# A change to a kernel

A Trainium2 kernel in raw Bass. Each change is traced through the code before it is run; then its result is given, and at the end why.

## The inputs

From the reference program:

~~~python
kernel_name = 'mk_adj_resnorm_d4_adj_r2_2de0ff'
~~~

The reference program's inputs, by name, type and shape:

~~~text
x: float32 [8, 1024, 128]
adj: float32 [1024, 1024]
L0_gnn_W: float32 [128, 128]
L0_gnn_b_lin: float32 [128]
L0_gnn_b: float32 [128]
L1_gnn_W1: float32 [128, 256]
L1_gnn_W2: float32 [256, 512]
L1_gnn_W3: float32 [512, 128]
L2_gnn_W1: float32 [256, 128]
L2_gnn_b1: float32 [256]
L2_gnn_g1: float32 [256]
L2_gnn_be1: float32 [256]
L2_gnn_W2: float32 [128, 256]
L2_gnn_b2: float32 [128]
L2_gnn_g2: float32 [128]
L2_gnn_be2: float32 [128]
L3_gnn_W: float32 [128, 384]
~~~

## The kernel

This version passes the check below. Parts that the changes do not touch are left out, as marked.

~~~python
from contextlib import ExitStack
import concourse.bass as bass
import concourse.mybir as mybir
F32 = mybir.dt.float32
F32R = mybir.dt.float32r
BF16 = mybir.dt.bfloat16
ALU = mybir.AluOpType
ACT = mybir.ActivationFunctionType
AX = mybir.AxisListType
P = 128
NB = 8
N = 1024
NT = N // P
C = 128
BANK = 512
HALVES = N // BANK
# ... lines 17 to 22 left out
class Mem:
    def __init__(self, nc, ctx, tag):
        self.nc, self.ctx, self.tag = nc, ctx, tag
    def sb(self, name, shape, dt=F32):
        return self.ctx.enter_context(self.nc.sbuf_tensor(f"{self.tag}_{name}", shape, dt))
    def ps(self, name, shape, dt=F32):
        return self.ctx.enter_context(self.nc.psum_tensor(f"{self.tag}_{name}", shape, dt))
# ... lines 30 to 33 left out
def setup(nc, x, adj, keep):
    with ExitStack() as ctx:
# ... lines 36 to 46 left out
        def _(sp):
            for t in range(NT):
                sp.dma_start(a_f[:, t, :], adj[t * P:(t + 1) * P, :]).then_inc(adj_in[t], 16)
# ... lines 50 to 52 left out
            sp.wait_ge(x_in, 16 * NB)
        @block.gpsimd
        def _(pool):
            nc.gpsimd.memset(keep.ident[:], 0.0).then_inc(zeroed, 1)
# ... lines 57 to 60 left out
        def _(dve):
            dve.wait_ge(ident_done, 1)
            nc.vector.tensor_copy(keep.ident_b[:], keep.ident[:]).then_inc(ident_cast, 1)
# ... lines 64 to 79 left out
        def _(act):
            for mt in range(NT):
                act.wait_ge(tr_done, mt + 1)
                nc.scalar.copy(keep.a2t[:, mt, :], pt[:, mt % 4, :]).then_inc(ev_done, 1)
class RowNorm:
# ... lines 85 to 97 left out
    def vector(self, nc, dve, y, n, slot):
        for t in range(self.width):
            nc.vector.bn_stats(self.stats[:, slot, t, :], y[:, t, :]).then_inc(self.own, 1)
        for t in range(self.width):
            dve.wait_ge(self.own, n * self.width + t + 1)
            dve.sem_inc(self.passed, 1)
            nc.vector.bn_aggr(self.mv[:, slot, t, :], self.stats[:, slot, t, :]).then_inc(self.mv_ready, 1)
# ... lines 105 to 110 left out
    def pool(self, nc, pool, y, out, n, slot):
# ... lines 112 to 114 left out
        nc.gpsimd.tensor_tensor(self.ve[:, slot, :], var, self.consts[:, 0, :], ALU.add).then_inc(self.pool_own, 1)
        nc.gpsimd.tensor_tensor(y, y, mean[:, :, None].broadcast_to(shape), ALU.subtract).then_inc(self.pool_own, 1)
        pool.wait_ge(self.pool_own, 2 + 3 * n + 2)
        nc.gpsimd.tensor_tensor(self.rstd[:, slot, :], self.ve[:, slot, :], self.consts[:, 1, :], ALU.pow).then_inc(self.pool_own, 1)
        pool.wait_ge(self.pool_own, 2 + 3 * n + 3)
        pool.sem_inc(self.pool_passed, 1)
        nc.gpsimd.tensor_tensor(out, y, self.rstd[:, slot, :, None].broadcast_to(shape), ALU.mult).then_inc(self.normed, 1)
def walk(eng, steps, lead, tail, step):
    def where(b, par, first, last):
        def at(k):
            if k < 0:
                return None if first else (b - 1, 1 - par, k + steps)
            if k >= steps:
                return None if last else (b + 1, 1 - par, k - steps)
            return b, par, k
        return at
    def graph(b, par, first=False, last=False):
        for st in range(steps):
            step(where(b, par, first, last), st)
    for st in range(-lead, 0):
        step(where(0, 0, True, False), st)
    graph(0, 0, first=True)
    with eng.Fori(0, NB // 2 - 1) as r:
        graph(2 * r + 1, 1)
        graph(2 * r + 2, 0)
    graph(NB - 1, 1, last=True)
    for st in range(steps, steps + tail):
        step(where(NB - 1, 1, False, True), st)
def layer0(nc, W, b_lin, b_out, keep):
    PAIRS = NT // 2
    PW = 2 * P
    PREP = 6
    STEPS = NT
    with ExitStack() as ctx:
# ... lines 149 to 162 left out
        rsum, rinv = m.sb("rsum", [P, NT]), m.sb("rinv", [P, NT])
        et = [m.sb(f"et{k}", [P, NT, PW]) for k in range(2)]
        oT = m.sb("oT", [P, 2, PW])
        y = m.sb("y", [P, 2, 2, C])
        norm = RowNorm(m, 2)
        pS = [m.ps(f"pS{k}", [P, HALVES, BANK]) for k in range(2)]
        pE = [m.ps(f"pE{k}", [P, BANK]) for k in range(2)]
        pV = m.ps("pV", [P, 2, PW])
        pX = m.ps("pX", [P, BANK])
        s = {n: m.sem(n) for n in (
            "w_in", "passed", "x_cur", "xb_done", "x_ps", "x_left", "hT_done", "hi_done", "s_ps", "t_done", "u_done", "l_done",
            "e_done", "et_ps0", "et_ps1", "et_done0", "et_done1", "v_ps", "oT_done", "o_ps", "rinv_done", "y_done")}
        CREDIT = {"t_done": 2, "et_ps1": 4, "et_done0": 1, "et_done1": 1, "v_ps": 2, "o_ps": 2, "y_done": 1, "x_left": 1}
        w_in = s["w_in"]
        block = ctx.enter_context(nc.Block())
        def done(eng, name, count):
            eng.wait_ge(s[name], count + CREDIT.get(name, 0))
        def free(eng, name, use):
            eng.wait_ge(s[name], use + 1)
        @block.sync
        def _(sp):
            sp.dma_start(w_f[:], W).then_inc(w_in, 16)
            sp.dma_start(bl[:], b_lin.rearrange("(p o) -> p o", o=1)).then_inc(w_in, 16)
            sp.dma_start(bo[:], b_out.rearrange("(o c) -> o c", o=1).broadcast_to([P, C])).then_inc(w_in, 16)
        @block.tensor
        def _(pe):
            def prepare(b, par, j):
# ... lines 190 to 194 left out
                free(pe, "x_left", b * PREP + j)
                for t in range(4):
                    cols = slice(t * P, (t + 1) * P)
                    if kind == 0:
                        last = nc.tensor.transpose(pX[:, cols], xc[:, (4 * n + t) * P:(4 * n + t + 1) * P], keep.ident[:])
                    elif kind == 2:
                        last = nc.tensor.transpose(pX[:, cols], hT[:, (4 * n + t) * P:(4 * n + t + 1) * P], keep.ident[:])
                if kind == 1:
                    last = nc.tensor.matmul(pX[:], w_f[:], xT[:, n * BANK:(n + 1) * BANK], start=True, stop=True)
                last.then_inc(s["x_ps"], 1)
            def turn(b, par, st):
                pe.wait_ge(s["e_done"], b * STEPS + st + 1)
                for k in range(2):
                    free(pe, f"et_done{k}", b * STEPS + st)
                    for j in range(4):
                        last = nc.tensor.transpose(pE[k][:, j * P:(j + 1) * P], e_s[:, st % 4, (4 * k + j) * P:(4 * k + j + 1) * P],
                                                   keep.ident[:])
                    last.then_inc(s[f"et_ps{k}"], 1)
            def scores(b, par, st):
                if st == 0:
                    done(pe, "x_left", b * PREP + 4)
                free(pe, "t_done", b * STEPS + st)
# ... lines 217 to 222 left out
            def attend(b, par, ib):
                done(pe, "et_done0", b * STEPS + 2 * ib + 2)
                done(pe, "et_done1", b * STEPS + 2 * ib + 2)
                if ib == 0:
                    done(pe, "x_left", b * PREP + PREP)
                free(pe, "y_done", b * PAIRS + ib)
                for j in range(NT):
                    last = nc.tensor.matmul(pV[:, 0, :], h_n[par][:, j, :], et[ib % 2][:, j, :], start=j == 0, stop=j == NT - 1)
                last.then_inc(s["v_ps"], 1)
            def turn_out(b, par, ib):
                pe.wait_ge(s["oT_done"], b * PAIRS + ib + 1)
                for i2 in range(2):
                    last = nc.tensor.transpose(pV[:, 1, i2 * P:(i2 + 1) * P], oT[:, ib % 2, i2 * P:(i2 + 1) * P], keep.ident[:])
                last.then_inc(s["o_ps"], 1)
            def step(at, st):
# ... lines 238 to 241 left out
                if (behind := at(st - 1)) and behind[2] % 2 == 1:
                    attend(behind[0], behind[1], behind[2] // 2)
                if (behind := at(st - 2)) and behind[2] % 2 == 1:
                    turn_out(behind[0], behind[1], behind[2] // 2)
                if 0 <= st < PREP and (later := at(st + STEPS)):
                    prepare(later[0], later[1], st)
            pe.wait_ge(w_in, 48)
            for j in range(PREP):
                prepare(0, 0, j)
            walk(pe, STEPS, 3, 3, step)
        @block.scalar
        def _(act):
            def prepare(b, par, j):
                kind, n = divmod(j, 2)
                part = slice(n * BANK, (n + 1) * BANK)
                act.wait_ge(s["x_ps"], b * PREP + j + 1)
                if kind == 0:
                    nc.scalar.copy(xT[:, part], pX[:]).then_inc(s["x_left"], 1)
                elif kind == 1:
                    nc.scalar.activation(hT[:, part], pX[:], ACT.Identity, bias=bl[:]).then_inc(s["hT_done"], 1)
                    act.wait_ge(s["hT_done"], b * HALVES + n + 1)
                    nc.scalar.copy(hT_hi[par][:, part], hT[:, part]).then_inc(s["hi_done"], 1)
                else:
                    nc.scalar.copy(h_n[par][:, 4 * n:4 * n + 4, :].rearrange("p t c -> p (t c)"), pX[:]).then_inc(s["x_left"], 1)
            def exponential(b, par, st):
                act.wait_ge(s["l_done"], b * STEPS + st + 1)
                nc.scalar.activation(e_s[:, st % 4, :], e_s[:, st % 4, :], ACT.Exp, bias=rmin[:, st:st + 1], scale=-1.0,
                                     accum_out=rsum[:, st:st + 1]).then_inc(s["e_done"], 1)
            def evacuate(b, par, st):
                if st % 2 == 0:
                    free(act, "v_ps", b * PAIRS + st // 2)
                for k in range(2):
                    done(act, f"et_ps{k}", b * STEPS + st + 1)
                    nc.scalar.copy(et[st // 2 % 2][:, 4 * k:4 * k + 4, (st % 2) * P:(st % 2 + 1) * P],
                                   pE[k][:].rearrange("p (j i) -> p j i", i=P)).then_inc(s[f"et_done{k}"], 1)
            def copy_sum(b, par, ib):
                done(act, "v_ps", b * PAIRS + ib + 1)
                free(act, "o_ps", b * PAIRS + ib)
                nc.scalar.copy(oT[:, ib % 2, :], pV[:, 0, :]).then_inc(s["oT_done"], 1)
            def step(at, st):
# ... lines 282 to 285 left out
                if (behind := at(st - 1)) and behind[2] % 2 == 1:
                    copy_sum(behind[0], behind[1], behind[2] // 2)
                if 0 <= st < PREP and (later := at(st + STEPS)):
                    prepare(later[0], later[1], st)
            act.wait_ge(w_in, 48)
            for j in range(PREP):
                prepare(0, 0, j)
            walk(act, STEPS, 1, 1, step)
        @block.gpsimd
        def _(pool):
            for name, n in CREDIT.items():
# ... lines 297 to 300 left out
            def take_x(b, par, first):
                if not first:
                    pool.wait_ge(s["x_ps"], (b - 1) * PREP + 2)
# ... lines 304 to 306 left out
                if not first:
                    free(pool, "y_done", (b - 1) * PAIRS)
                nc.gpsimd.tensor_tensor(xb[:, par], xc[:].rearrange("p (t c) -> p t c", c=C),
                                        bo[:, None, :].broadcast_to([P, NT, C]), ALU.add).then_inc(s["xb_done"], 1)
            def step(at, st):
                if st == 0 and (later := at(STEPS)):
                    take_x(later[0], later[1], False)
                if (behind := at(st - 3)) and behind[2] % 2 == 1:
                    b, par, ib = behind[0], behind[1], behind[2] // 2
                    norm.pool(nc, pool, y[:, ib % 2], keep.x_all[:, bass.ds(b * BC + ib * PW, PW)].rearrange("p (t c) -> p t c", c=C),
                              b * PAIRS + ib, ib % 2)
            take_x(0, 0, True)
            walk(pool, STEPS, 0, 3, step)
        @block.vector
        def _(dve):
            def prepare(b, par, j):
                kind, n = divmod(j, 2)
                if kind == 1:
                    part = slice(n * BANK, (n + 1) * BANK)
                    dve.wait_ge(s["hi_done"], b * HALVES + n + 1)
                    nc.vector.tensor_tensor(hT_lo[par][:, part], hT[:, part], as_f32(hT_hi[par][:, part]), ALU.subtract)\
                        .then_inc(s["x_left"], 1)
            def masked(b, par, st):
                done(dve, "s_ps", b * STEPS + st + 1)
                nc.vector.tensor_tensor(t_s[:, st % 4, :], pS[st % 2][:].rearrange("p a b -> p (a b)"), keep.neg_a[:, st, :],
                                        ALU.mult).then_inc(s["t_done"], 1)
            def no_edge(b, par, st):
                done(dve, "t_done", b * STEPS + st + 1)
                free(dve, "et_ps1", b * STEPS + st)
                nc.vector.tensor_scalar(e_s[:, st % 4, :], t_s[:, st % 4, :], 0.0, -NEG, ALU.is_equal, ALU.mult).then_inc(s["u_done"], 1)
            def row_min(b, par, st):
                dve.wait_ge(s["u_done"], b * STEPS + st + 1)
                dve.sem_inc(s["passed"], 1)
                nc.vector.tensor_tensor_reduce(out=e_s[:, st % 4, :], in0=e_s[:, st % 4, :], in1=t_s[:, st % 4, :],
                                               scale=1.0, scalar=3e38, op0=ALU.add, op1=ALU.min,
                                               accum_out=rmin[:, st:st + 1]).then_inc(s["l_done"], 1)
            def finish(b, par, ib):
                two = slice(2 * ib, 2 * ib + 2)
                nc.vector.reciprocal(rinv[:, two], rsum[:, two]).then_inc(s["rinv_done"], 1)
                dve.wait_ge(s["rinv_done"], b * PAIRS + ib + 1)
                done(dve, "o_ps", b * PAIRS + ib + 1)
                if ib == 0:
                    dve.wait_ge(s["xb_done"], b + 1)
                norm.wait_slot(dve, b * PAIRS + ib)
                for i2 in range(2):
                    t = 2 * ib + i2
                    last = nc.vector.scalar_tensor_tensor(out=y[:, ib % 2, i2, :], in0=pV[:, 1, i2 * P:(i2 + 1) * P],
                                                          scalar=rinv[:, t:t + 1], in1=xb[:, par, t, :], op0=ALU.mult, op1=ALU.add)
                last.then_inc(s["y_done"], 1)
                done(dve, "y_done", b * PAIRS + ib + 1)
                norm.vector(nc, dve, y[:, ib % 2], b * PAIRS + ib, ib % 2)
            def step(at, st):
# ... lines 359 to 364 left out
                if (behind := at(st - 2)) and behind[2] % 2 == 1:
                    finish(behind[0], behind[1], behind[2] // 2)
                if 0 <= st < PREP and (later := at(st + STEPS)):
                    prepare(later[0], later[1], st)
            for j in range(PREP):
                prepare(0, 0, j)
            walk(dve, STEPS, 3, 3, step)
class Order:
    def __init__(self, jobs):
        self.jobs = jobs
        self.index = {j: n for n, (j, _) in enumerate(jobs)}
        self.trip = {"p": len(jobs), "a": sum("a" in e for _, e in jobs), "d": sum("d" in e for _, e in jobs)}
    def bank(self, job):
        return self.index[job] % 8
    def count(self, who, job):
        n = self.index[job] + 1
        return n if who == "p" else sum(who in e for _, e in self.jobs[:n])
    def before(self, job, back=8):
        n = self.index[job] - back
# ... lines 384 to 389 left out
def layer1(nc, W1, W2, W3, keep):
# ... lines 391 to 412 left out
    with ExitStack() as ctx:
# ... lines 414 to 424 left out
        ps = [m.ps(f"ps{k}", [P, BANK]) for k in range(8)]
# ... lines 426 to 428 left out
        def bank(job):
            return ps[order.bank(job)]
        @block.sync
        def _(sp):
            sp.dma_start(w1_f[:], W1).then_inc(s["w_in"], 16)
            sp.dma_start(w2_f[:].rearrange("p (k h) -> p k h", h=H2), W2.rearrange("(k p) h -> p k h", p=P)).then_inc(s["w_in"], 16)
            sp.dma_start(w3[:], W3.rearrange("(k p) h -> p k h", p=P)).then_inc(s["w_in"], 16)
        @block.tensor
        def _(pe):
            pe.wait_ge(s["w_split"], 4)
            with pe.Fori(0, NB // G) as r:
# ... lines 440 to 445 left out
                def free(job):
                    before = order.before(job)
                    if before:
                        emptied(before[0])
                def over_nodes(job, g, col, n):
                    free(job)
# ... lines 452 to 458 left out
                def h2(g, n):
                    for q in range(B2):
                        job = ("h2", g, n, q)
                        free(job)
# ... lines 463 to 468 left out
                def s3(g, n):
                    job = ("s3", g, n)
                    free(job)
# ... lines 472 to 482 left out
                for g in range(G):
                    for n in range(NT // 2):
                        job = ("h1", g, n)
                        free(job)
# ... lines 487 to 511 left out
                for g in range(G):
                    for n in range(HALVES):
                        job = ("o", g, n)
                        free(job)
                        emptied(("z", g, n))
                        for t in range(4):
                            last = nc.tensor.transpose(bank(job)[:, t * P:(t + 1) * P], zt[:, g, n, t * P:(t + 1) * P], keep.ident[:])
                        last.then_inc(filled, 1)
        @block.scalar
        def _(act):
            with act.Fori(0, NB // G) as r:
# ... lines 523 to 543 left out
        def _(pool):
            norm.pool_init(nc, pool)
            with pool.Fori(0, NB // G) as r:
# ... lines 547 to 551 left out
        def _(dve):
            dve.wait_ge(s["w_in"], 48)
            split_weights(nc, dve, ((w1_f[:], w1_hi[:], w1_lo[:]), (w2_f[:], w2_hi[:], w2_lo[:])), s["w_split"])
            with dve.Fori(0, NB // G) as r:
# ... lines 556 to 592 left out
def layer2_graph(nc, W1, W2, keep, l2):
    with ExitStack() as ctx:
# ... lines 595 to 605 left out
        pt = m.ps("pt", [P, 4, N], BF16)
        pw = m.ps("pw", [P, 2 * H])
        pd = m.ps("pd", [P, HALVES, BANK])
# ... lines 609 to 612 left out
        def _(sp):
            sp.dma_start(w1[:], W1.rearrange("(k p) d -> p k d", p=P)).then_inc(s["w_in"], 16)
            sp.dma_start(w2[:], W2).then_inc(s["w_in"], 16)
# ... lines 616 to 623 left out
        def _(pe):
# ... lines 625 to 631 left out
            for k in range(KH):
                nc.tensor.transpose(pw[:, k * P:(k + 1) * P], w1[:, k, :], keep.ident[:])
            for k in range(KH):
                last = nc.tensor.transpose(pw[:, H + k * P:H + (k + 1) * P], w2[:, k * P:(k + 1) * P], keep.ident[:])
# ... lines 636 to 642 left out
        def _(act):
# ... lines 644 to 647 left out
            nc.scalar.copy(wt_f[:], pw[:]).then_inc(s["wt_done"], 1)
            act.wait_ge(s["pd_done"], 1)
            nc.scalar.copy(l2.dinv_all[:], pd[:].rearrange("p a b -> p (a b)")).then_inc(s["bc_done"], 1)
        @block.vector
        def _(dve):
            nc.vector.tensor_reduce(rows[:], keep.neg_a[:], axis=AX.X, op=ALU.add).then_inc(s["rows_done"], 1)
            for mt in range(NT):
                dve.wait_ge(s["ev_done"], mt + 1)
                d = keep.a2t[:, mt, mt * P:(mt + 1) * P]
                nc.vector.tensor_tensor(d, as_f32(d), keep.ident[:], ALU.add).then_inc(s["diag_done"], 1)
            dve.wait_ge(s["diag_done"], NT)
            nc.vector.tensor_reduce(cols[:], as_f32(keep.a2t[:]), axis=AX.X, op=ALU.add).then_inc(s["cols_done"], 1)
            for mt in range(NT):
                if mt >= 2:
                    dve.wait_ge(s["dd_done"], mt - 1)
                nc.vector.tensor_tensor_reduce(out=scratch[:, mt % 2, :], in0=as_f32(keep.a2t[:, mt, mt * P:(mt + 1) * P]), in1=keep.ident[:],
                                               scale=1.0, scalar=0.0, op0=ALU.mult, op1=ALU.add,
                                               accum_out=diag[:, mt:mt + 1]).then_inc(s["dd_done"], 1)
# ... lines 666 to 672 left out
            for t in range(NT):
                nc.vector.tensor_scalar(spread[:, t, :], keep.ident[:], l2.dinv[:, t:t + 1], None, ALU.mult).then_inc(s["spread_done"], 1)
            dve.wait_ge(s["wt_done"], 1)
            split_weights(nc, dve, ((wt_f[:, 0:H], l2.w1_hi[:], l2.w1_lo[:]), (wt_f[:, H:2 * H], l2.w2_hi[:], l2.w2_lo[:])), s["w_split"])
def layer2_hidden(nc, b1, keep, l2):
# ... lines 678 to 685 left out
    with ExitStack() as ctx:
# ... lines 687 to 691 left out
        ps = [m.ps(f"ps{k}", [P, BANK]) for k in range(8)]
# ... lines 693 to 695 left out
        def bank(job):
            return ps[order.bank(job)]
        @block.sync
        def _(sp):
            for k in range(KH):
                sp.dma_start(b_s[:, k:k + 1], b1[k * P:(k + 1) * P].rearrange("(p o) -> p o", o=1)).then_inc(s["b_in"], 16)
        @block.tensor
        def _(pe):
            with pe.Fori(0, NB // G) as r:
# ... lines 705 to 730 left out
        def _(act):
            act.wait_ge(s["b_in"], 16 * KH)
            with act.Fori(0, NB // G) as r:
                for job, by in jobs:
                    g, n = job[1], job[-1]
                    part = slice(n * BANK, (n + 1) * BANK)
                    if job[0] == "agg":
                        act.wait_ge(s["agg_done"], r * dp + order.count("d", job))
                        nc.scalar.copy(a_hi[g][:, part], agg[g][:, part]).then_inc(act_out, 1)
# ... lines 740 to 745 left out
        def _(dve):
            with dve.Fori(0, NB // G) as r:
# ... lines 748 to 768 left out
def batch_norm_terms(nc, dve, stats, g, be, t, sems, k, done):
# ... lines 770 to 778 left out
    nc.vector.tensor_tensor(t["shift"][:, k:k + 1], be, t["mean_s"][:, k:k + 1], ALU.subtract).then_inc(done, 1)
# ... lines 780 to 783 left out
def layer2_output(nc, g1, be1, b2, g2, be2, keep, l2):
    KH, H = 2, 2 * P
    with ExitStack() as ctx:
# ... lines 787 to 791 left out
        stats2 = m.sb("stats2", [P, NB * HALVES * 6])
# ... lines 793 to 797 left out
        ps = [m.ps(f"ps{k}", [P, HALVES, BANK]) for k in range(2)]
        pz = [m.ps(f"pz{k}", [P, HALVES, BANK]) for k in range(2)]
        s = {n: m.sem(n) for n in ("w_in", "init", "passed", "own1", "var1", "rstd1", "bn1", "own2", "var2", "rstd2", "bn2", "r_done", "r_hi",
                                   "r_lo", "o_ps", "o_done", "stats", "z_done", "z_ps", "y_done", "normed")}
        oT = l2.hT[:, 0, :]
        block = ctx.enter_context(nc.Block())
        @block.sync
        def _(sp):
            for i, v in enumerate((g1, be1)):
                for k in range(KH):
                    sp.dma_start(gb1[:, i, k:k + 1], v[k * P:(k + 1) * P].rearrange("(p o) -> p o", o=1)).then_inc(s["w_in"], 16)
            for k, v in enumerate((b2, g2, be2)):
                sp.dma_start(gb2[:, k:k + 1], v.rearrange("(p o) -> p o", o=1)).then_inc(s["w_in"], 16)
        @block.gpsimd
        def _(pool):
# ... lines 813 to 821 left out
            with pool.Fori(0, NB // 2) as r:
# ... lines 823 to 828 left out
        def _(pe):
            with pe.Fori(0, NB // 2) as r:
                b = 2 * r
                for g in range(2):
                    pe.wait_ge(s["r_lo"], b + g + 1)
                    for n in range(HALVES):
                        for k in range(KH):
                            for i, (w, v) in enumerate(((l2.w2_hi, r_hi), (l2.w2_hi, r_lo), (l2.w2_lo, r_hi))):
                                last = nc.tensor.matmul(ps[g][:, n, :], w[:, k * P:(k + 1) * P], v[:, g, k, n * BANK:(n + 1) * BANK],
                                                        start=k == 0 and i == 0, stop=k == KH - 1 and i == 2)
                    last.then_inc(s["o_ps"], 1)
            with pe.Fori(0, NB // 2) as r:
                b = 2 * r
                for g in range(2):
                    pe.wait_ge(s["z_done"], b + g + 1)
                    for t in range(NT):
                        last = nc.tensor.transpose(pz[g][:, t // 4, (t % 4) * P:(t % 4 + 1) * P], z[:, g, t * P:(t + 1) * P], keep.ident[:])
                    last.then_inc(s["z_ps"], 1)
        @block.scalar
        def _(act):
            act.wait_ge(s["w_in"], 16 * (2 * KH + 3))
            act.wait_ge(s["bn1"], KH)
            with act.Fori(0, NB // 2) as r:
# ... lines 852 to 856 left out
                for g in range(2):
                    act.wait_ge(s["o_ps"], b + g + 1)
                    act.sem_inc(s["passed"], 1)
                    nc.scalar.activation(oT[:, bass.ds((b + g) * N, N)], flat(ps[g]), ACT.Identity,
                                         bias=gb2[:, 0:1]).then_inc(s["o_done"], 1)
            act.wait_ge(s["bn2"], 1)
            with act.Fori(0, NB // 2) as r:
                b = 2 * r
                for g in range(2):
                    nc.scalar.activation(z[:, g, :], oT[:, bass.ds((b + g) * N, N)], ACT.Identity, bias=t2["shift"][:],
                                         scale=t2["scale"][:]).then_inc(s["z_done"], 1)
                act.wait_ge(s["y_done"], b + 2)
        @block.vector
        def _(dve):
# ... lines 871 to 874 left out
            with dve.Fori(0, NB // 2) as r:
# ... lines 876 to 881 left out
                for g in range(2):
                    dve.wait_ge(s["o_done"], b + g + 1)
                    for n in range(HALVES):
                        nc.vector.bn_stats(stats2[:, bass.ds(((b + g) * HALVES + n) * 6, 6)],
                                           oT[:, bass.ds((b + g) * N + n * BANK, BANK)]).then_inc(s["stats"], 1)
            dve.wait_ge(s["stats"], NB * HALVES)
            batch_norm_terms(nc, dve, stats2[:], gb2[:, 1:2], gb2[:, 2:3], t2, (s["own2"], s["var2"], s["rstd2"]), 0, s["bn2"])
            with dve.Fori(0, NB // 2) as r:
                b = 2 * r
                for g in range(2):
# ... lines 892 to 894 left out
                    nc.vector.tensor_tensor(y[:, g].rearrange("p t c -> p (t c)"), flat(pz[g]), x_g, ALU.add).then_inc(s["y_done"], 1)
                    dve.wait_ge(s["y_done"], b + g + 1)
                    norm.vector(nc, dve, y[:, g], b + g, g)
def layer2(nc, W1, b1, g1, be1, W2, b2, g2, be2, keep):
    H = W1.shape[0]
    with ExitStack() as ctx:
        m = Mem(nc, ctx, "l2")
        l2 = Keep()
        l2.hT = m.sb("hT", [P, H // P, NB * N])
        l2.stats = m.sb("stats", [P, H // P, NB * HALVES * 6])
        l2.dinv, l2.dinv_all = m.sb("dinv", [P, NT]), m.sb("dinv_all", [P, N])
        l2.w1_hi, l2.w1_lo = m.sb("w1_hi", [P, H], F32R), m.sb("w1_lo", [P, H], F32R)
        l2.w2_hi, l2.w2_lo = m.sb("w2_hi", [P, H], F32R), m.sb("w2_lo", [P, H], F32R)
        layer2_graph(nc, W1, W2, keep, l2)
        layer2_hidden(nc, b1, keep, l2)
        layer2_output(nc, g1, be1, b2, g2, be2, keep, l2)
def layer3(nc, W, keep, out):
    NH, HD = 4, 32
    PAIRS = NT // 2
    STEPS = NT * NH
# ... lines 915 to 923 stand in the diff
        w = m.sb("w", [P, 3 * C])
        has_edge = m.sb("has_edge", [P, 3, NT])
        xT = m.sb("xT", [P, N])
        hi_s, lo_s = m.sb("hi_s", [P, N], F32R), m.sb("lo_s", [P, N], F32R)
        k4 = [m.sb(f"k4_{k}", [P, NH, N], F32R) for k in range(2)]
        q4 = m.sb("q4", [P, NH, N], F32R)
# ... lines 930 to 936 stand in the diff
        norm = RowNorm(m, 2)
        pS = [m.ps(f"pS{k}", [P, HALVES, BANK]) for k in range(2)]
        pE = [m.ps(f"pE{k}", [P, BANK]) for k in range(2)]
        pV = m.ps("pV", [P, 2, PW])
        pX = m.ps("pX", [P, BANK])
        s = {n: m.sem(n) for n in (
# ... lines 943 to 949 stand in the diff
        def free(eng, name, use):
            eng.wait_ge(s[name], use + 1)
        @block.sync
        def _(sp):
            sp.dma_start(w[:, 0:2 * C], W[:, 0:2 * C]).then_inc(s["out_done0"], 16)
            sp.dma_start(w[:, 2 * C:3 * C], W[:, 2 * C:3 * C]).then_inc(s["out_done1"], 16)
            def stack_k(b, par):
                done(sp, "x_left", b * NP + ORDER.index((K, 1)) + 1)
                for g in range(4):
                    for h in range(NH):
                        sp.dma_start(as_f32(k4[par][g * HD:(g + 1) * HD, h, :]),
                                     as_f32((hi_s, lo_s)[g % 2][h * HD:(h + 1) * HD, :])).then_inc(s["k_in"], 16)
            def stack_q(b, half):
                part = slice(half * BANK, (half + 1) * BANK)
                for g in range(4):
                    for h in range(NH):
                        sp.dma_start(as_f32(q4[g * HD:(g + 1) * HD, h, part]),
                                     as_f32((hi_s, lo_s)[g // 2][h * HD:(h + 1) * HD, part])).then_inc(s[f"q_in{half}"], 16)
            def store(b, v):
                norm.wait_done(sp, b * PAIRS + v)
                sp.sem_inc(s["sp_passed"], 1)
# ... lines 971 to 981 stand in the diff
                    stack_q(later[0], 0)
                if st == STEPS - 1 and (later := at(st + STEPS)):
                    done(sp, "s_ps", later[0] * STEPS)
                    stack_q(later[0], 1)
            stack_k(0, 0)
# ... lines 987 to 993 stand in the diff
        def _(pool):
            for name, n in CREDIT.items():
                for _ in range(n):
                    pool.sem_inc(s[name], 1)
            norm.pool_init(nc, pool)
            def take_x(b, par, first):
                if not first:
# ... lines 1001 to 1013 stand in the diff
                j = ORDER.index((kind, n))
                if j == 0:
                    pe.wait_ge(s["x_cur"], b + 1)
                free(pe, "x_left", b * NP + j)
                if kind == X:
                    for t in range(4):
                        last = nc.tensor.transpose(pX[:, t * P:(t + 1) * P], v_n[par][:, 4 * n + t, :], keep.ident[:])
                elif kind == V:
                    for t in range(4):
                        at = (4 * n + t) * P
                        last = nc.tensor.matmul(pX[:, t * P:(t + 1) * P], xT[:, at:at + P], w[:, 2 * C:3 * C], start=True, stop=True)
                else:
                    at = C if kind == K else 0
                    last = nc.tensor.matmul(pX[:], w[:, at:at + C], xT[:, n * BANK:(n + 1) * BANK], start=True, stop=True)
                last.then_inc(s["x_ps"], 1)
            def turn(b, par, st):
                pe.wait_ge(s["e_done"], b * STEPS + st + 1)
                for k in range(2):
                    free(pe, f"et_done{k}", b * STEPS + st)
                    for j in range(4):
                        last = nc.tensor.transpose(pE[k][:, j * P:(j + 1) * P], e_s[:, st % 4, (4 * k + j) * P:(4 * k + j + 1) * P],
                                                   keep.ident[:])
                    last.then_inc(s[f"et_ps{k}"], 1)
            def scores(b, par, st):
                ib, h, i2 = st // 8, st % 8 // 2, st % 2
                at = (2 * ib + i2) * P
                free(pe, "l_done", b * STEPS + st)
                if st == 0:
                    pe.wait_ge(s["k_in"], LOADS * (b + 1))
                if st in (0, STEPS // 2):
                    pe.wait_ge(s[f"q_in{2 * st // STEPS}"], LOADS * (b + 1))
                for k in range(HALVES):
# ... lines 1046 to 1064 stand in the diff
            def step(at, st):
                if now := at(st):
# ... lines 1067 to 1083 stand in the diff
                part = slice(n * BANK, (n + 1) * BANK)
                if (kind, n) == (K, 0):
                    if not (isinstance(b, int) and b == 0):
                        act.wait_ge(s["q_in1"], LOADS * b)
                if (kind, n) == (Q, 0):
                    act.wait_ge(s["k_in"], LOADS * (b + 1))
                act.wait_ge(s["x_ps"], b * NP + ORDER.index((kind, n)) + 1)
                if kind == X:
                    nc.scalar.copy(xT[:, part], pX[:]).then_inc(s["x_left"], 1)
                elif kind == V:
                    nc.scalar.copy(v_n[par][:, 4 * n:4 * n + 4, :].rearrange("p t c -> p (t c)"), pX[:]).then_inc(s["x_left"], 1)
                else:
                    nc.scalar.activation(hi_s[:, part], pX[:], ACT.Copy, scale=-SCALE if kind == Q else 1.0).then_inc(s["hi_done"], 1)
# ... lines 1097 to 1103 stand in the diff
                    free(act, "v_ps", b * PAIRS + ib)
                done(act, "et_ps0", b * STEPS + st + 1)
                nc.scalar.copy(et[ib % 2][:, h, 0:4, i2 * P:(i2 + 1) * P], pE[0][:].rearrange("p (j i) -> p j i", i=P))\
                    .then_inc(s["et_done0"], 1)
            def copy_sum(b, par, ib):
                done(act, "v_ps", b * PAIRS + ib + 1)
                free(act, "o_ps", b * PAIRS + ib)
                nc.scalar.copy(oT[:, ib % 2, :], pV[:, 0, :]).then_inc(s["oT_done"], 1)
            def step(at, st):
                if ahead := at(st + 1):
# ... lines 1114 to 1126 stand in the diff
                if kind in (K, Q):
                    part = slice(n * BANK, (n + 1) * BANK)
                    dve.wait_ge(s["hi_done"], b * 4 + 2 * (kind == Q) + n + 1)
                    nc.vector.scalar_tensor_tensor(out=lo_s[:, part], in0=pX[:], scalar=-SCALE if kind == Q else 1.0,
                                                   in1=as_f32(hi_s[:, part]), op0=ALU.mult, op1=ALU.subtract).then_inc(s["x_left"], 1)
            nc.vector.tensor_scalar(keep.neg_a[:], keep.neg_a[:], 0.0, -NO_EDGE, ALU.is_equal, ALU.mult).then_inc(s["penalty"], 1)
            dve.wait_ge(s["penalty"], 1)
            nc.vector.tensor_reduce(has_edge[:, 0, :], keep.neg_a[:], axis=AX.X, op=ALU.min).then_inc(s["any0"], 1)
            dve.wait_ge(s["any0"], 1)
            nc.vector.tensor_scalar(has_edge[:, 0, :], has_edge[:, 0, :], 0.0, None, ALU.is_equal).then_inc(s["any1"], 1)
            dve.wait_ge(s["any1"], 1)
            nc.vector.reciprocal(has_edge[:, 1, :], has_edge[:, 0, :]).then_inc(s["any2"], 1)
            dve.wait_ge(s["any2"], 1)
            nc.vector.tensor_tensor(has_edge[:, 2, :], has_edge[:, 0, :], has_edge[:, 1, :], ALU.mult).then_inc(s["any3"], 1)
            dve.wait_ge(s["any3"], 1)
            def row_min(b, par, st):
                ib, i2 = st // 8, st % 2
                done(dve, "s_ps", b * STEPS + st + 1)
                free(dve, "et_ps1", b * STEPS + st)
                dve.sem_inc(s["passed"], 1)
                nc.vector.tensor_tensor_reduce(out=e_s[:, st % 4, :], in0=pS[st % 2][:].rearrange("p a b -> p (a b)"),
                                               in1=keep.neg_a[:, 2 * ib + i2, :], scale=1.0, scalar=3e38, op0=ALU.add, op1=ALU.min,
                                               accum_out=rmin[:, st:st + 1]).then_inc(s["l_done"], 1)
            def evacuate(b, par, st):
                ib, h, i2 = st // 8, st % 8 // 2, st % 2
                if st % 8 == 0:
                    free(dve, "v_ps", b * PAIRS + ib)
                done(dve, "et_ps1", b * STEPS + st + 1)
                nc.vector.tensor_copy(et[ib % 2][:, h, 4:8, i2 * P:(i2 + 1) * P], pE[1][:].rearrange("p (j i) -> p j i", i=P))\
                    .then_inc(s["et_done1"], 1)
# ... lines 1157 to 1163 stand in the diff
                dve.wait_ge(s["rinv1"], n + 1)
                done(dve, "o_ps", n + 1)
                norm.wait_slot(dve, n)
                dve.wait_ge(s[f"out_done{slot}"], 16 * (b * (PAIRS // 2) + v // 2 + 1))
                for i2 in range(2):
                    nc.vector.tensor_tensor(y[:, slot, i2, :].rearrange("p (h d) -> p h d", d=HD),
                                            pV[:, 1, i2 * P:(i2 + 1) * P].rearrange("p (h d) -> p h d", d=HD),
                                            rinv[:, slot, i2, :, None].broadcast_to([P, NH, HD]), ALU.mult)\
                        .then_inc(s["pV_left" if i2 else "scaled"], 1)
                done(dve, "pV_left", n + 1)
                y_two = y[:, slot].rearrange("p t c -> p (t c)")
                nc.vector.tensor_tensor(y_two, y_two, keep.x_all[:, bass.ds(b * BC + v * PW, PW)], ALU.add).then_inc(s["y_done"], 1)
                dve.wait_ge(s["y_done"], n + 1)
                norm.vector(nc, dve, y[:, slot], n, slot)
            def step(at, st):
                if ahead := at(st + 2):
# ... lines 1180 to 1192 stand in the diff
        m = Mem(nc, ctx, "keep")
        keep = Keep()
        keep.x_all = m.sb("x_all", [P, NB * BC])
        keep.neg_a = m.sb("neg_a", [P, NT, N], BF16)
        keep.ident = m.sb("ident", [P, P])
        keep.ident_b = m.sb("ident_b", [P, P], BF16)
        with ExitStack() as graph:
            keep.a2t = Mem(nc, graph, "graph").sb("a2t", [P, NT, N], F32R)
            setup(nc, x, adj, keep)
            layer0(nc, L0_W, L0_b_lin, L0_b, keep)
            layer1(nc, L1_W1, L1_W2, L1_W3, keep)
            layer2(nc, L2_W1, L2_b1, L2_g1, L2_be1, L2_W2, L2_b2, L2_g2, L2_be2, keep)
        layer3(nc, L3_W, keep, out)
_INS = ["x", "adj", "L0_gnn_W", "L0_gnn_b_lin", "L0_gnn_b", "L1_gnn_W1", "L1_gnn_W2", "L1_gnn_W3", "L2_gnn_W1", "L2_gnn_b1",
        "L2_gnn_g1", "L2_gnn_be1", "L2_gnn_W2", "L2_gnn_b2", "L2_gnn_g2", "L2_gnn_be2", "L3_gnn_W"]
def kernel(**inputs):
    import numpy as np
    import concourse.bacc as bacc
    from concourse.bass_utils import run_bass_kernel_spmd
    nc = bacc.Bacc("TRN2", target_bir_lowering=False, num_devices=1)
# ... lines 1213 to 1217 left out
    args.append(nc.dram_tensor("out_x", (NB, N, C), F32, kind="ExternalOutput").ap())
    graph_layers(nc, *args)
    return run_bass_kernel_spmd(nc, [arrays], core_ids=[0]).results[0]["out_x"]
~~~

## The check

Each version is built for the chip and then run in the instruction-level simulator with its race detector on. The run must end, and the outputs must be finite and agree with the reference within bounds. A version can fail by a data race, a semaphore race, a deadlock, NaN or inf, wrong values, a read of memory that it has not written, or a refusal by the build. The simulator fills memory that was never written with NaN and refuses most reads of bytes that still belong to an earlier tile.

## Change 1, to the kernel above

~~~diff
--- before.py
+++ after.py
@@ -915,9 +915,10 @@
     PW = 2 * P
     SCALE = float(HD) ** -0.5
     X, K, V, Q = range(4)
-    PREP = {1: (X, 0), 2: (X, 1), 9: (K, 0), 10: (K, 1), 12: (V, 0), 13: (V, 1), 20: (Q, 0), 21: (Q, 1)}
+    PREP = {9: (X, 0), 10: (X, 1), 11: (K, 0), 12: (K, 1), 15: (V, 0), 16: (V, 1), 19: (Q, 0), 20: (Q, 1)}
     ORDER = list(PREP.values())
     NP = len(ORDER)
+    ATTEND = {0: [0], 1: [1], 2: [2], 3: [3], 4: [4], 5: [5], 6: [6, 7]}
     LOADS = 16 * 4 * NH
     with ExitStack() as ctx:
         m = Mem(nc, ctx, "l3")
@@ -930,7 +931,7 @@
         v_n = [m.sb(f"v_n{k}", [P, NT, C]) for k in range(2)]
         e_s = m.sb("e_s", [P, 4, N])
         rmin = m.sb("rmin", [P, STEPS])
-        rsum, rinv = m.sb("rsum", [P, 2, 2, NH]), m.sb("rinv", [P, 2, 2, NH])
+        rsum, rinv = m.sb("rsum", [P, PAIRS, 2, NH]), m.sb("rinv", [P, 2, 2, NH])
         et = [m.sb(f"et{k}", [P, NH, NT, PW]) for k in range(2)]
         oT = m.sb("oT", [P, 2, PW])
         y = m.sb("y", [P, 2, 2, C])
@@ -943,7 +944,7 @@
             "passed", "sp_passed", "penalty", "any0", "any1", "any2", "any3", "x_cur", "x_ps", "x_left", "hi_done", "k_in", "q_in0", "q_in1",
             "s_ps", "l_done", "e_done", "et_ps0", "et_ps1", "et_done0", "et_done1", "v_ps", "oT_done", "o_ps",
             "rinv0", "rinv1", "scaled", "pV_left", "y_done", "out_done0", "out_done1")}
-        CREDIT = {"l_done": 2, "et_ps1": 4, "et_done0": 1, "et_done1": 1, "v_ps": 2, "o_ps": 2, "pV_left": 1, "x_left": 1}
+        CREDIT = {"l_done": 2, "et_ps1": 4, "et_done0": 1, "et_done1": 1, "v_ps": 2, "oT_done": 1, "o_ps": 2, "pV_left": 1, "x_left": 1}
         block = ctx.enter_context(nc.Block())
         def done(eng, name, count):
             eng.wait_ge(s[name], count + CREDIT.get(name, 0))
@@ -971,11 +972,11 @@
                 sp.dma_start(out[bass.ds(b, 1), v * PW:(v + 1) * PW, :].rearrange("o (t p) c -> p (o t) c", p=P), y[:, v % 2])\
                     .then_inc(s[f"out_done{v % 2}"], 16)
             def step(at, st):
-                if (behind := at(st - 5)) and behind[2] % 8 == 7:
+                if (behind := at(st - 12)) and behind[2] % 8 == 7:
                     store(behind[0], behind[2] // 8)
-                if st == 11 and (later := at(st + STEPS)):
+                if st == 13 and (later := at(st + STEPS)):
                     stack_k(later[0], later[1])
-                if st == 22 and (later := at(st + STEPS)):
+                if st == 21 and (later := at(st + STEPS)):
                     done(sp, "x_left", later[0] * NP + NP)
                     sp.sem_inc(s["sp_passed"], 1)
                     done(sp, "s_ps", (later[0] - 1) * STEPS + STEPS // 2)
@@ -987,7 +988,7 @@
             done(sp, "x_left", NP)
             stack_q(0, 0)
             stack_q(0, 1)
-            walk(sp, STEPS, 0, 5, step)
+            walk(sp, STEPS, 0, 12, step)
             for k in range(2):
                 sp.wait_ge(s[f"out_done{k}"], 16 * (NB * PAIRS // 2 + 1))
         @block.gpsimd
@@ -1001,13 +1002,13 @@
                     pool.wait_ge(s["v_ps"], (b - 1) * PAIRS + CREDIT["v_ps"])
                 nc.gpsimd.tensor_copy(v_n[par][:].rearrange("p t c -> p (t c)"), keep.x_all[:, bass.ds(b * BC, BC)]).then_inc(s["x_cur"], 1)
             def step(at, st):
-                if st == 0 and (later := at(STEPS)):
+                if st == 8 and (later := at(STEPS)):
                     take_x(later[0], later[1], False)
-                if (behind := at(st - 4)) and behind[2] % 8 == 7:
+                if (behind := at(st - 11)) and behind[2] % 8 == 7:
                     n, v = behind[0] * PAIRS + behind[2] // 8, behind[2] // 8
                     norm.pool(nc, pool, y[:, v % 2], y[:, v % 2], n, v % 2)
             take_x(0, 0, True)
-            walk(pool, STEPS, 0, 4, step)
+            walk(pool, STEPS, 0, 11, step)
         @block.tensor
         def _(pe):
             def prepare(b, par, kind, n):
@@ -1046,19 +1047,22 @@
                     last = nc.tensor.matmul(pS[st % 2][:, k, :], q4[:, h, at:at + P], k4[par][:, h, k * BANK:(k + 1) * BANK],
                                             start=True, stop=True)
                 last.then_inc(s["s_ps"], 1)
-            def attend(b, par, ib):
-                done(pe, "et_done0", b * STEPS + 8 * ib + 8)
-                done(pe, "et_done1", b * STEPS + 8 * ib + 8)
-                if ib == 0:
-                    done(pe, "x_left", b * NP + ORDER.index((V, 1)) + 1)
-                free(pe, "pV_left", b * PAIRS + ib)
-                for j in range(NT):
+            def attend(b, par, ib, tiles):
+                if 0 in tiles:
+                    done(pe, "et_done0", b * STEPS + 8 * ib + 8)
+                    done(pe, "et_done1", b * STEPS + 8 * ib + 8)
+                    if ib == 0:
+                        done(pe, "x_left", b * NP + ORDER.index((V, 1)) + 1)
+                    free(pe, "oT_done", b * PAIRS + ib)
+                for j in tiles:
                     for h in range(NH):
                         last = nc.tensor.matmul(pV[h * HD:(h + 1) * HD, 0, :], v_n[par][:, j, h * HD:(h + 1) * HD],
                                                 et[ib % 2][:, h, j, :], start=j == 0, stop=j == NT - 1)
-                last.then_inc(s["v_ps"], 1)
+                if NT - 1 in tiles:
+                    last.then_inc(s["v_ps"], 1)
             def turn_out(b, par, ib):
-                pe.wait_ge(s["oT_done"], b * PAIRS + ib + 1)
+                done(pe, "oT_done", b * PAIRS + ib + 1)
+                free(pe, "pV_left", b * PAIRS + ib)
                 for i2 in range(2):
                     last = nc.tensor.transpose(pV[:, 1, i2 * P:(i2 + 1) * P], oT[:, ib % 2, i2 * P:(i2 + 1) * P], keep.ident[:])
                 last.then_inc(s["o_ps"], 1)
@@ -1067,17 +1071,17 @@
                     turn(*now)
                 if ahead := at(st + 3):
                     scores(*ahead)
-                if (behind := at(st - 1)) and behind[2] % 8 == 7:
-                    attend(behind[0], behind[1], behind[2] // 8)
-                if (behind := at(st - 3)) and behind[2] % 8 == 7:
+                if (behind := at(st - 9)) and behind[2] % 8 == 7:
                     turn_out(behind[0], behind[1], behind[2] // 8)
+                if (behind := at(st - 8)) and behind[2] % 8 in ATTEND:
+                    attend(behind[0], behind[1], behind[2] // 8, ATTEND[behind[2] % 8])
                 if st in PREP and (later := at(st + STEPS)):
                     prepare(later[0], later[1], *PREP[st])
             pe.wait_ge(s["out_done0"], 16)
             pe.wait_ge(s["out_done1"], 16)
             for kind, n in ORDER:
                 prepare(0, 0, kind, n)
-            walk(pe, STEPS, 3, 4, step)
+            walk(pe, STEPS, 3, 9, step)
         @block.scalar
         def _(act):
             def prepare(b, par, kind, n):
@@ -1097,7 +1101,7 @@
             def exponential(b, par, st):
                 act.wait_ge(s["l_done"], b * STEPS + st + 1 + CREDIT["l_done"])
                 nc.scalar.activation(e_s[:, st % 4, :], e_s[:, st % 4, :], ACT.Exp, bias=rmin[:, st:st + 1], scale=-1.0,
-                                     accum_out=rsum[:, st // 8 % 2, st % 2, st % 8 // 2:st % 8 // 2 + 1]).then_inc(s["e_done"], 1)
+                                     accum_out=rsum[:, st // 8, st % 2, st % 8 // 2:st % 8 // 2 + 1]).then_inc(s["e_done"], 1)
             def evacuate(b, par, st):
                 ib, h, i2 = st // 8, st % 8 // 2, st % 2
                 if st % 8 == 0:
@@ -1114,13 +1118,13 @@
                     exponential(*ahead)
                 if now := at(st):
                     evacuate(*now)
-                if (behind := at(st - 2)) and behind[2] % 8 == 7:
+                if (behind := at(st - 8)) and behind[2] % 8 == 7:
                     copy_sum(behind[0], behind[1], behind[2] // 8)
                 if st in PREP and (later := at(st + STEPS)):
                     prepare(later[0], later[1], *PREP[st])
             for kind, n in ORDER:
                 prepare(0, 0, kind, n)
-            walk(act, STEPS, 1, 2, step)
+            walk(act, STEPS, 1, 8, step)
         @block.vector
         def _(dve):
             def prepare(b, par, kind, n):
@@ -1157,7 +1161,7 @@
             def finish(b, par, v):
                 n, slot = b * PAIRS + v, v % 2
                 two = slice(2 * v, 2 * v + 2)
-                nc.vector.reciprocal(rinv[:, slot], rsum[:, slot]).then_inc(s["rinv0"], 1)
+                nc.vector.reciprocal(rinv[:, slot], rsum[:, v]).then_inc(s["rinv0"], 1)
                 dve.wait_ge(s["rinv0"], n + 1)
                 nc.vector.tensor_tensor(rinv[:, slot], rinv[:, slot], has_edge[:, 2, two, None].broadcast_to([P, 2, NH]), ALU.mult)\
                     .then_inc(s["rinv1"], 1)
@@ -1180,13 +1184,13 @@
                     row_min(*ahead)
                 if now := at(st):
                     evacuate(*now)
-                if (behind := at(st - 3)) and behind[2] % 8 == 7:
+                if (behind := at(st - 10)) and behind[2] % 8 == 7:
                     finish(behind[0], behind[1], behind[2] // 8)
                 if st in PREP and (later := at(st + STEPS)):
                     prepare(later[0], later[1], *PREP[st])
             for kind, n in ORDER:
                 prepare(0, 0, kind, n)
-            walk(dve, STEPS, 2, 4, step)
+            walk(dve, STEPS, 2, 10, step)
 def graph_layers(nc, x, adj, L0_W, L0_b_lin, L0_b, L1_W1, L1_W2, L1_W3, L2_W1, L2_b1, L2_g1, L2_be1, L2_W2, L2_b2, L2_g2, L2_be2,
                  L3_W, out):
     with ExitStack() as ctx:
~~~

### Trace

1. The hunks, all in `layer3` (`STEPS` = 32, `PAIRS` = 4, `NP` = 8; n = 4b + ib numbers the pairs).
- `PREP` steps move; the order of kinds is unchanged. `ATTEND` is new.
- `rsum` grows to `[P, 4, 2, NH]`, 64 bytes more per partition.
- `CREDIT` gains `"oT_done": 1`.
- SP: `store` lags 12, `stack_k` at step 13, first `stack_q` at 21, tail 12.
- Pool: `take_x` at step 8, `norm.pool` lags 11, tail 11.
- PE: `attend` is spread over 7 steps and waits on `oT_done`; the `pV_left` wait moves to `turn_out`; lags 8 and 9; tail 9. Both touch `pV`.
- ACT: `rsum` is indexed by `st // 8`; `copy_sum` lags 8; tail 8.
- DVE: `finish` reads `rsum[:, v]` and lags 10; tail 10.

2. Schedule for pair ib, in step numbers. `attend`: `st - 8 = 8ib + j`, so steps 8ib+8 to 8ib+14, with tiles 6 and 7 and the `v_ps` increment at 8ib+14. `copy_sum` runs at 8ib+15, `turn_out` at 8ib+16, `finish` at 8ib+17, `norm.pool` at 8ib+18, `store` at 8ib+19. The last pair (ib = 3) needs steps 38 and 40 (PE), 39, 41, 42, 43. The tails `range(32, 32 + tail)` end at 40, 39, 41, 42, 43, so each is reached.

3. Layout of `pV`. The shape `[P, 2, PW]` in fp32 is 2 × 256 × 4 = 2048 bytes per partition, the size of one bank. The Trainium skill, "PSUM — Partial Sum Buffer", states that two engines on one bank and quadrant at once collide even on disjoint columns, and that guarding goes by bank, not by address. `pV[:, 0]` and `pV[:, 1]` must therefore be treated as one resource.

4. PE step 16, first graph. `turn_out(0)` comes first in the step. `done(pe, "oT_done", 1)` needs 2: credit 1 plus `copy_sum(0)`. `free(pe, "pV_left", 0)` needs 1, met by the credit. Two transposes write `pV[:, 1]` and raise `o_ps` to 3. Then `attend(ib=1, [0])` follows: `et_done0` and `et_done1` need 17 (evacuations of step 15), and `free(pe, "oT_done", 1)` needs 2, already met. Four matmuls write `pV[h*32:(h+1)*32, 0, :]`, one per quadrant, with `start=True`.

5. Is the byte-level order on `pV[:, 0]` kept? Its reader is `copy_sum(0)`, whose increment both waits of step 4 require. `copy_sum(1)` waits `done(act, "v_ps", 2)` = 4, the last matmul of pair 1. By the Trainium skill, "TensorE: Matmul & The Clock Gate", matmuls finish in program order, so that increment covers the group. The half is ordered both ways.

6. Do the transposes break an open accumulation? A `start` clears the written-bits of the whole bank on the quadrants it writes. The transposes of `turn_out(n)` at 8ib+16 come after the group of pair n closed (8ib+14) and before `start` of pair n+1 in the same step. `turn`, `scores` and `prepare` between the tiles write `pE`, `pS`, `pX`, other tensors. A `start` clears bits, not data, so `pV[:, 1]` keeps its values. The sums stand.

7. Is DVE's read of the bank ordered against the PE's writes? `finish(0)` at DVE step 17 waits `done(dve, "o_ps", 1)` = 3, then reads `pV[:, 1, i2*P:(i2+1)*P]` on all 128 partitions in two `tensor_tensor` instructions, raising `pV_left` to 2. The PE meanwhile issues `attend(1)` at steps 16 to 22 into `pV[:, 0]`. Among the PE waits in those steps:
- `attend` with tiles 1 to 7 has no wait.
- `turn(st)` needs `et_done1 >= st + 1`, DVE's `evacuate(st - 1)`. `finish` stands after `evacuate(17)` in DVE step 17, so `turn(18)` is met before `finish`. Only `turn(19)`, needing `evacuate(18)`, comes after it on the DVE queue.
- `scores(st + 3)` needs `l_done >= st + 4`, credit 2 included, so `row_min(st + 1)`, issued at DVE step st − 1. Again step 19 is the first to follow `finish`.
- `free(pe, "pV_left", 1)` now sits in `turn_out(1)` at step 24.

So tiles 0, 1 and 2 (PE steps 16, 17, 18) carry no wait on the reads. In the other direction, DVE's waits before the reads: `row_min(19)` needs `s_ps` of `scores(19)`, PE step 16, issued before `attend`; `evacuate(17)` needs `et_ps1` of `turn(17)`, which follows tile 0. Tile 0 is thus complete before the reads. Tile 1 (after `turn(17)`) and tile 2 are ordered neither before nor after them. The removed line `free(pe, "pV_left", b * PAIRS + ib)` in `attend` made the PE's writes to this bank wait until `finish(n-1)` had read it. The same gap recurs for every pair up to n = 30; `finish(31)` has no `attend` beside it. This is a PE write against a DVE read on one bank, all four quadrants.

8. ACT against DVE on the bank. `copy_sum(1)` at 23 follows `v_ps` from PE step 22, which follows `turn(22)` and so `evacuate(21)` on DVE, issued after `finish(0)`. `finish(1)` follows `o_ps`, which follows `oT_done`. These two readers stay apart.

9. Deadlock on `v_ps`. ACT's printed `free(act, "v_ps", b*PAIRS + ib)` at step 16 (ib = 2) needs 3: credit 2 plus `attend(0)` from PE step 14. Its guarding condition `st % 8 == 0` is printed, and DVE has the same wait. `et[0]` is released by exactly that increment. At step 24 the need is 4, given at PE step 22. No cycle forms.

10. `rsum`. `finish(0)` reads `rsum[:, 0]` at step 17; with two slots `exponential(16)` would have overwritten it. With four, the next write is `exponential(32)`, behind `l_done` from `row_min(32)`, issued by DVE after `finish(0)`. For v = 3 the read falls at next-graph step 9 and the rewrite is `exponential(24)`. All eight entries per pair are written before the read, ordered through `o_ps`.

11. `take_x` overwrites `v_n[par]` for later graph L. The wait `v_ps >= (L-1)*4 + 2` means all attends of graph L−2, which end at step 6 of graph L−1. Pool reaches it at step 8, before `norm.pool` at step 10; PE's `x_cur` wait is at step 9. Other waits of `take_x` are left out. The printed one holds.

12. SP. `stack_k` at 13 waits for `x_left` of (K,1), PE/ACT/DVE step 12. It overwrites `k4[par]`, last read by graph L−2's scores, earlier on the PE than that `x_ps`. ACT's (Q,0) at 19 needs `k_in`; SP's earlier `store` at step 11 needs `norm.pool` at 10, which needs `finish` at 9. At 21 SP needs (Q,1) from step 20 and `s_ps` of 16 scores. `finish(v)` needs the store of v−2, issued 14 steps earlier. All point backwards in steps.

13. Weighing. The counts, tails and accumulation flags close, with no deadlock or wrong sum found. The fault in step 7 is structural: matmuls of tiles 1 and 2 of `attend(1)` write the bank of `pV` with nothing ordering them against DVE's reads in `finish(0)`, first at steps 17 and 18 of graph 0 in layer 3. The bytes are disjoint, so a report depends on the conflict being tracked by bank or on the accesses overlapping in time; with 31 pairs exposed, it is likely. The forecast is a data race in the form of a PSUM bank conflict on `pV`.

Verdict before the run: it fails with a data race (chance of passing: 17 in 100).

### Result

The version failed with a data race.

~~~text
PsumBankConflict: PSUM bank conflict (core 0): DVE READ(l3_pV) and the earlier PE WRITE(l3_pV) both use PSUM bank 6, partitions 0-31, and nothing orders them: the earlier instruction is PE instruction #4195 and engine DVE is only synchronized with PE instructions through #4192.
Prior Instruction I-6184 :  PE Matmult out=[dt.float32@l3_pV_set:[[512, 32], [1, 256]]] in=[dt.float32@l3_et1_set+256:[[8192, 128], [1, 256]], dt.float32@l3_v_n0_set+128:[[1024, 128], [1, 32]]] start_tensor_calc=False stop_tensor_calc=False tile_size=(128, 32) tile_position=(0, 0) 
Current Instruction I-9638 : DVE TensorTensor wait:S[l3_out_done0]>=16 out=[dt.float32@l3_y_set:[[512, 128], [1, 128]]] in=[dt.float32@l3_pV_set+256:[[512, 128], [1, 128]], dt.float32@l3_rinv_set:[[16, 128], [1, 4], [0, 32]]] op=AluOpType.mult  update:S[l3_scaled]++1
~~~

## Trying a fix

Step 7 found it: PE #4195 is tile 1 of `attend(1)`; #4192, the last transpose of `turn(17)`, bounds DVE. In the tail no `evacuate` covers tile 0, so waiting at tile 1 falls short. Tile 0 must wait on `pV_left`, with `finish` one step earlier to avoid deadlock.

~~~diff
--- before.py
+++ after.py
@@ -1055,4 +1055,5 @@
                         done(pe, "x_left", b * NP + ORDER.index((V, 1)) + 1)
                     free(pe, "oT_done", b * PAIRS + ib)
+                    free(pe, "pV_left", b * PAIRS + ib)
                 for j in tiles:
                     for h in range(NH):
@@ -1185,5 +1186,5 @@
                 if now := at(st):
                     evacuate(*now)
-                if (behind := at(st - 10)) and behind[2] % 8 == 7:
+                if (behind := at(st - 9)) and behind[2] % 8 == 7:
                     finish(behind[0], behind[1], behind[2] // 8)
                 if st in PREP and (later := at(st + STEPS)):
~~~

Every tile of `attend(n)` now follows both reads of `finish(n-1)`. The risk is a cycle: at PE step 16 the wait needs `finish(0)` in DVE step 16, whose `evacuate(16)` needs only `turn(16)` and whose `o_ps` needs `turn_out(0)`, both issued earlier. At lag 10 `evacuate(17)` would have needed `turn(17)`, behind the wait. The tail has no such `turn`. The `out_done` wait still points backwards; left-out `wait_slot` likely does too. Chance of passing: 85 in 100.

The patched version passed the check.

The run confirms the patched order on `pV`; the version was not run on a chip. It cures the fault: all tiles follow `finish(n-1)`, at the cost of their overlap with its reads. The wait in `turn_out` is now redundant and can go.

"`evacuate(16)` needs only `turn(16)`" is false: it also waits on `v_ps`, met at PE step 14. "Must" is too strong: starting the tiles one step later also avoids the cycle. The body of `wait_slot` is left out, so its order was guessed; the run ended without a deadlock.

## Why change 1 failed

The deciding rule comes from the Trainium skill, "PSUM — Partial Sum Buffer": two engines on one bank and quadrant at the same time collide even on disjoint columns. Before the change, `free(pe, "pV_left", b * PAIRS + ib)` in `attend` held the matmuls until the previous `finish` had read `pV[:, 1]`.

On a chip (not run), that page gives `PSUM_COLLISION` and mostly wrong reads where the two accesses overlap in time.

The trace in hindsight. Step 7 decided it, on the bank size of step 3, and it named the pair of instructions in the message. Its "The same gap recurs" is too narrow for the last pair: in the tail no `turn` or `evacuate` follows, so all eight tiles of `attend(31)` lack an order against `finish(30)`.

Three other statements are false:
- Step 4: "`turn_out(0)` comes first in the step". `turn(16)` and `scores(19)` precede it.
- Step 8: "These two readers stay apart". In the tail nothing orders `copy_sum(31)` against `finish(30)`; the patched version orders them through `pV_left` and `v_ps`.
- Step 11: "Other waits of `take_x` are left out". The function is printed whole, and the `v_ps` wait is its only one.

Step 10 reaches a true result by a wrong path: `reciprocal` stands before the `o_ps` wait, and its order comes from `et_ps1`, through the `e_done` wait of `turn`.

The doubt in step 13 is settled: the checker reports a missing order on a bank even where the bytes are disjoint.

To carry over. When a change moves a semaphore wait or spreads matmuls over several steps, list every tensor or part of one that shares the PSUM bank they write, and check each matmul, not only the first, for an order against the VectorE or ScalarE reads and writes of that bank in the same quadrants. Repeat the check in the loop's tail, where the waits that gave the order by chance may be gone.
